# A change to a kernel

A Trainium2 kernel in Tile for eight cores. Each change is traced through the code before it is run; then its result is given, and at the end why.

## The inputs

From the reference program:

~~~python
kernel_name = 'mk_early_fusion_d1_tok_img768_r4_a8b857'
~~~

The reference program's inputs, by name, type and shape, before any split over the cores:

~~~text
x: bfloat16 [32, 224, 224, 3]
txt: bfloat16 [32, 77, 192]
L0_tok_W: bfloat16 [3840, 192]
L0_tok_b: bfloat16 [192]
L0_attn_ln_w: bfloat16 [192]
L0_attn_w_comp: bfloat16 [192, 128]
L0_attn_w_qkv: bfloat16 [128, 576]
L0_attn_w_reso: bfloat16 [128, 48]
L0_attn_qn_w: bfloat16 [16]
L0_attn_kn_w: bfloat16 [16]
L0_attn_w_outgate: bfloat16 [128, 192]
L0_attn_head_decay: bfloat16 [12]
L0_attn_temperature: bfloat16 [1]
L0_attn_w_proj: bfloat16 [192, 192]
L0_attn_memn_w: bfloat16 [192]
L0_attn_ffn_ln_w: bfloat16 [192]
L0_attn_w1: bfloat16 [192, 512]
L0_attn_w2: bfloat16 [192, 512]
L0_attn_w3: bfloat16 [512, 192]
L0_ffn_router_w: bfloat16 [8, 192]
L0_ffn_w1: bfloat16 [8, 192, 768]
L0_ffn_b1: bfloat16 [8, 768]
L0_ffn_w2: bfloat16 [8, 768, 192]
L0_ffn_b2: bfloat16 [8, 192]
~~~

## The kernel

This version passes the check below. Parts that the changes do not touch are left out, as marked.

~~~python
from contextlib import ExitStack, nullcontext
import numpy as np
import concourse.bass as bass
import concourse.tile as tile
from concourse import mybir
F32 = mybir.dt.float32
F16 = mybir.dt.float16
BF16 = mybir.dt.bfloat16
I32 = mybir.dt.int32
ALU = mybir.AluOpType
ACT = mybir.ActivationFunctionType
AX = mybir.AxisListType
ENG = mybir.EngineType
CORES = ("core_a", "core_b", "hbm")
BLOCKS = ((0, 1), (2, 3), (4, 5), (6, 7), (8,))
NB = len(BLOCKS)
ATTN_AT, ATTN_LEN = (0, 12, 35, 60, 85), (50, 60, 60, 60, 55)
MOE_AT, MOE_LEN = {0: 50, 1: 75, 4: 150}, {0: 30, 1: 30, 4: 15}
SPARSE = (2, 3)
SPARSE_AT, SPARSE_LEN = 122, 50
T0 = BLOCKS[SPARSE[0]][0]
NS = sum(len(BLOCKS[b]) for b in SPARSE)
NSLOT = (2 * 128 * NS - 8) // 128 + 8
ROW = 256
NCOL = 1152
def input_shard_spec():
    return {
        "x": (CORES, None, None, None),
        "txt": (CORES, None, None),
    }
def _constants():
    p = np.arange(128)
    ident = np.eye(128)
    causal = (p[:, None] <= p[None, :]).astype(np.float64)
    block = causal * ((p[:, None] // 32) == (p[None, :] // 32))
    km = np.zeros((128, 4, 17))
    km[p, p // 32, :] = (p % 32 < 16)[:, None]
    c16 = np.concatenate([ident, causal, block, km.reshape(128, -1)], axis=1).astype(np.float16)
    pos = np.stack([p, 128 + p, 256 + p % 32], 1)
    inv = 1.0 / 10000.0 ** (np.arange(0, 16, 2) / 16.0)
    fr = pos[:, :, None] * inv[None, None, :]
    cos = np.concatenate([np.cos(fr), np.cos(fr)], -1)
    sin = np.concatenate([-np.sin(fr), np.sin(fr)], -1)
    misc = -np.stack([(p % 16 < 8), (p % 16 >= 8)], 1).astype(np.float64)
    c32 = np.concatenate(
        [cos.reshape(128, -1), sin.reshape(128, -1), pos + 1.0, misc], axis=1
    ).astype(np.float32)
    return c16, c32
def kernel(tc: tile.TileContext, ins: dict, outs: list) -> None:
    nc = tc.nc
    out = outs[0]
    V, A, G, PE = nc.vector, nc.scalar, nc.gpsimd, nc.tensor
    c16_np, c32_np = _constants()
    c16_d = nc.inline_tensor(c16_np, name="c16_tab")
    c32_d = nc.inline_tensor(c32_np, name="c32_tab")
    def bc(ap, axis, n):
        ap = ap.unsqueeze(axis)
        shape = list(ap.shape)
        shape[axis] = n
        return ap.to_broadcast(shape)
    with (
        tc.sbuf_pool(name="const", bufs=1) as cp,
        tc.sbuf_pool(name="big", bufs=1) as bp,
        tc.tile_pool(name="dram", bufs=1, space=bass.MemoryType.DRAM) as dp_,
        tc.psum_pool(name="psa", bufs=3) as pa_pool,
        tc.psum_pool(name="psb", bufs=2) as pb_pool,
        tc.psum_pool(name="psd", bufs=1) as pd_pool,
        tc.psum_pool(name="psw", bufs=2) as pw_pool,
    ):
        def ps(dtype=F32, b=1):
            pool = pb_pool if b % 2 else pa_pool
            return pool.tile([128, 512 if dtype == F32 else 1024], dtype, name="ps_t", tag="ps")
        def ps2():
            return pw_pool.tile([128, 512], F32, name="pw_t", tag="pw")
        def psd():
            return pd_pool.tile([128, 512], F32, name="pd_t", tag="pd")
        stack = ExitStack()
        patch = ExitStack()
        xp_ = patch.enter_context(tc.sbuf_pool(name="patch", bufs=1))
        xs = xp_.tile([56, 2, 14, 384], BF16, name="xs")
        xv = ins["x"].rearrange("i (y t p) (g x) c -> (i y) t p g (x c)", y=14, t=2, g=14)
        xsv = xs[:].rearrange("q t g (p f) -> q t p g f", p=8)
        wraw = xp_.tile([128, 2, 15, 192], BF16, name="wraw")
        wv = ins["L0_tok_W"].rearrange("(t p k) d -> p t k d", t=2, p=128)
        txs = cp.tile([77, 4, 192], BF16, name="txs")
        c16 = cp.tile([128, c16_np.shape[1]], F16, name="c16")
        c32 = cp.tile([128, c32_np.shape[1]], F32, name="c32")
        wcb = cp.tile([96, 2, 128], BF16, name="wcb")
        wall = cp.tile([128, 816], BF16, name="wall")
        wpb = cp.tile([96, 2, 192], BF16, name="wpb")
        wfb = cp.tile([96, 2, 1024], BF16, name="wfb")
        w3b = cp.tile([128, 4, 192], BF16, name="w3b")
        rwb = cp.tile([8, 192], BF16, name="rwb")
        b2b = cp.tile([8, 192], BF16, name="b2b")
        m1a = bp.tile([128, 8, 768], BF16, name="m1a")
        m1b = bp.tile([128, 8, 768], BF16, name="m1b")
        m2 = bp.tile([128, 8, 6, 192], BF16, name="m2")
        nc.sync.dma_start(c16[:], c16_d[:])
        nc.scalar.dma_start(c32[:], c32_d[:])
        for p in range(8):
            (nc.sync, nc.scalar)[p % 2].dma_start(xsv[:, 0, p], xv[:, 0, p])
        nc.scalar.dma_start(wraw[:, 0], wv[:, 0])
        nc.scalar.dma_start(wraw[:, 1], wv[:, 1])
        for p in range(8):
            nc.sync.dma_start(xsv[:, 1, p], xv[:, 1, p])
# ... lines 106 to 126 left out
        causal = c16[:, 128:256]
        blockm = c16[:, 256:384]
        kvm = c16[:, 384:384 + 68]
        cosv = c32[:, 0:48].rearrange("p (s d) -> p s d", s=3)
        sinv = c32[:, 48:96].rearrange("p (s d) -> p s d", s=3)
        posv = c32[:, 96:99]
        nL, nR = (c32[:, 99 + j:100 + j] for j in range(2))
        def vec2(name, src):
            t = cp.tile([96, 2], BF16, name=name + "_b")
            nc.gpsimd.dma_start(t[:], src.rearrange("(m p) -> p m", p=96), allow_slow_non_contiguous=True)
            f = cp.tile([96, 2], F32, name=name)
            G.tensor_copy(f[:], t[:])
            return f
        tokb = vec2("tokb", ins["L0_tok_b"])
        lnw = vec2("lnw", ins["L0_attn_ln_w"])
        memw = vec2("memw", ins["L0_attn_memn_w"])
        ffw = vec2("ffw", ins["L0_attn_ffn_ln_w"])
        def bvec(name, src, n):
            t = cp.tile([128, n], BF16, name=name + "_b")
            nc.gpsimd.dma_start(t[:], src.partition_broadcast(128))
            f = cp.tile([128, n], F32, name=name)
            G.tensor_copy(f[:], t[:])
            return f
        qw = bvec("qw", ins["L0_attn_qn_w"][:], 16)
        kw = bvec("kw", ins["L0_attn_kn_w"][:], 16)
        hdec = bvec("hdec", ins["L0_attn_head_decay"][:], 12)
        temp = bvec("temp", ins["L0_attn_temperature"][:], 1)
        idb = cp.tile([128, 128], BF16, name="idb")
        V.tensor_copy(idb[:], id16)
        dummy = psd()
        def warm(rhs, n):
            with tc.high_priority(offset=-100000):
                for _ in range(n):
                    PE.matmul(dummy[:, 0:rhs.shape[-1]], lhsT=id16, rhs=rhs, start=True, stop=True)
        warm(c16[:, 0:452], 22)
        def rsqrt(y, x, n):
            xi = x.bitcast(I32)
            t = wk.tile([128, 72], I32, name="rs_t", tag="rs_t")
            y0 = wk.tile([128, 72], I32, name="rs_y", tag="rs_y")
            u = wk.tile([128, 72], F32, name="rs_u", tag="rs_u")
            V.tensor_scalar(t[:, :n], xi, 1, None, ALU.logical_shift_right)
            V.tensor_scalar(y0[:, :n], t[:, :n], -1.0, float(0x5F3759DF), ALU.mult, ALU.add)
            cur = y0[:, :n].bitcast(F32)
            for it in range(2):
                V.scalar_tensor_tensor(u[:, :n], cur, -0.5, x, ALU.mult, ALU.mult)
                V.tensor_tensor(u[:, :n], u[:, :n], cur, ALU.mult)
                nxt = y if it == 1 else cur
                V.scalar_tensor_tensor(nxt, u[:, :n], 1.5, cur, ALU.add, ALU.mult)
                cur = nxt
        w5 = wraw[:].rearrange("p t (k c) d -> p t k c d", k=5)
        fw, wL, wR, wG, cL, cR = (
            xp_.tile([128, 2, 3, 192], F16, name="w_" + n) for n in ("in", "l", "r", "g", "cl", "cr"))
        for t in range(2):
            W0, W1, W2, W3, W4 = (w5[:, t, k] for k in range(5))
            WP, WQ = (W1, W3) if t == 0 else (W2, W4)
            s12, s34, hp_ = (
                xp_.tile([128, 3, 192], F16, name="s%d" % n, tag="s%d" % n, bufs=2) for n in range(3))
            with tc.high_priority(offset=1000):
                G.tensor_tensor(hp_[:], W0, WP, ALU.add)
                G.tensor_tensor(wG[:, t], hp_[:], WQ, ALU.add)
            V.tensor_tensor(s12[:], W1, W2, ALU.add)
            V.tensor_tensor(s34[:], W3, W4, ALU.add)
            V.tensor_tensor(fw[:, t], W0, s12[:], ALU.add)
            V.tensor_tensor(fw[:, t], fw[:, t], s34[:], ALU.add)
            V.scalar_tensor_tensor(wL[:, t], s34[:], nL, fw[:, t], ALU.mult, ALU.add)
            V.scalar_tensor_tensor(wR[:, t], s12[:], nR, fw[:, t], ALU.mult, ALU.add)
            V.scalar_tensor_tensor(cL[:, t], WQ, nL, wG[:, t], ALU.mult, ALU.add)
            V.scalar_tensor_tensor(cR[:, t], WP, nR, wG[:, t], ALU.mult, ALU.add)
        xT = xp_.tile([128, 6, 14, 56], BF16, name="xT")
        for t in range(2):
            xg = xs[:, t].rearrange("q g (f c) -> q g c f", c=3)
            for c in range(3):
                pt = pw_pool.tile([128, 1024], BF16, name="pt", tag="pw")
                for g in range(14):
                    PE.transpose(pt[:, g * 56:(g + 1) * 56], xg[:, g, c], idb[0:56, 0:56])
                src = pt[:, 0:784].rearrange("p (g q) -> p g q", g=14)
                A.copy(xT[:, 3 * t + c], src)
                warm(xT[:, 3 * t + c].rearrange("p g q -> p (g q)")[:, 0:256], 6)
        hT = bp.tile([96, 2, NCOL], F16, name="hT")
        V.memset(hT[:, :, 1024:1152], 0.0)
        acc = {}
        for m in range(2):
            for hf in range(2):
                acc[m, hf] = ps(b=(2 * m + hf) // 3)
        started = set()
        def tmm(m, hf, oap, lhsT, rhs, last=False):
            st = (m, hf) not in started
            started.add((m, hf))
            PE.matmul(oap, lhsT=lhsT, rhs=rhs, start=st, stop=last, skip_group_check=True)
        for ck in range(6):
            t, c = divmod(ck, 3)
            gs = slice(1, 14) if t == 0 else slice(0, 13)
            ge = 0 if t == 0 else 13
            xv4 = xT[:, ck].rearrange("p g (i y) -> p g i y", y=14)
            last = ck == 5
            for m in range(2):
                ms = slice(96 * m, 96 * m + 96)
                a0_, a1_ = (acc[m, hf][0:96, 0:392].rearrange("p (g i y) -> p g i y", g=7, i=4) for hf in range(2))
                tmm(m, 0, a0_[:, 1:7, :, gs], fw[:, t, c, ms], xv4[:, 1:7, :, gs])
                tmm(m, 1, a1_[:, 0:6, :, gs], fw[:, t, c, ms], xv4[:, 7:13, :, gs])
                tmm(m, 0, a0_[:, 0, :, gs], wL[:, t, c, ms], xv4[:, 0, :, gs])
                tmm(m, 1, a1_[:, 6, :, gs], wR[:, t, c, ms], xv4[:, 13, :, gs])
                tmm(m, 0, a0_[:, 1:7, :, ge], wG[:, t, c, ms], xv4[:, 1:7, :, ge])
                tmm(m, 1, a1_[:, 0:6, :, ge], wG[:, t, c, ms], xv4[:, 7:13, :, ge])
                tmm(m, 0, a0_[:, 0, :, ge], cL[:, t, c, ms], xv4[:, 0, :, ge], last)
                tmm(m, 1, a1_[:, 6, :, ge], cR[:, t, c, ms], xv4[:, 13, :, ge], last)
        for m in range(2):
            hv = hT[:, m, 0:1024].rearrange("p (i t) -> p i t", i=4)[:, :, 0:196].rearrange(
                "p i (y g) -> p g i y", y=14)
            for hf in range(2):
                av = acc[m, hf][0:96, 0:392].rearrange("p (g i y) -> p g i y", g=7, i=4)
                ho = hv[:, 7 * hf:7 * hf + 7]
                if m == 0:
                    V.tensor_scalar(ho, av, tokb[:, m:m + 1], None, ALU.add)
                else:
                    A.activation(ho, av, ACT.Identity, bias=tokb[:, m:m + 1])
        tp = ps(BF16)
        tpv = tp[0:96, 0:640].rearrange("p (m i t) -> p m i t", m=2, i=4)
        for m in range(2):
# ... lines 246 to 251 left out
        wk = stack.enter_context(tc.sbuf_pool(name="work", bufs=2, reuse_waits="tile"))
        wqk = cp.tile([128, 384], BF16, name="wqk")
        G.tensor_copy(wqk[:].rearrange("p (s d h) -> p s h d", s=2, d=16),
                      wall[:, 0:384].rearrange("p (s h d) -> p s h d", s=2, h=12))
        wl = cp.tile([96, 2, 128], F16, name="wl")
        for m in range(2):
            V.tensor_scalar(wl[:, m], wcb[:, m], lnw[:, m:m + 1], 0.5, ALU.mult, ALU.mult)
        ones = cp.tile([96, 96], F16, name="ones")
        V.memset(ones[:], 1.0)
        pm = ps()
        for m in range(2):
            PE.matmul(pm[0:96, 0:128], lhsT=ones[:], rhs=wl[:, m], start=m == 0, stop=m == 1)
        wcc = cp.tile([96, 2, 128], F16, name="wcc")
        for m in range(2):
            V.scalar_tensor_tensor(wcc[:, m], pm[0:96, 0:128], -1.0 / 192.0, wl[:, m], ALU.mult, ALU.add)
        wp = cp.tile([96, 2, 192], F16, name="wp")
        wf = cp.tile([96, 2, 1024], F16, name="wf")
        for m in range(2):
            V.tensor_scalar(wp[:, m], wpb[:, m], memw[:, m:m + 1], 0.5, ALU.mult, ALU.mult)
            V.tensor_scalar(wf[:, m], wfb[:, m], ffw[:, m:m + 1], None, ALU.mult)
        rp = ps(BF16)
        PE.transpose(rp[:, 0:8], rwb[:, 0:128], idb[0:8, 0:8])
        PE.transpose(rp[0:64, 8:16], rwb[:, 128:192], idb[0:8, 0:8])
        rT = cp.tile([128, 2, 8], BF16, name="rT")
        V.tensor_copy(rT[:, 0], rp[:, 0:8])
        V.tensor_copy(rT[0:64, 1], rp[0:64, 8:16])
        ctab = cp.tile([128, 3, 2, 16, 12], F16, name="ctab")
        stab = cp.tile([128, 3, 2, 16, 12], F16, name="stab")
        for j, w in enumerate((qw, kw)):
            cw = cp.tile([128, 3, 16], F16, name="cw%d" % j)
            sw = cp.tile([128, 3, 16], F16, name="sw%d" % j)
# ... lines 283 to 287 left out
        dk = cp.tile([128, 12], F32, name="dk")
# ... lines 289 to 291 left out
        dtt = cp.tile([128, 12], F32, name="dtt")
        V.tensor_scalar(dtt[:], dk[:], -1.0, 1.0, ALU.mult, ALU.add)
        lnd = cp.tile([128, 12], F32, name="lnd")
        A.activation(lnd[:], dk[:], ACT.Ln)
        dtab = cp.tile([128, 3, 24], F32, name="dtab")
        for j in range(3):
            A.activation(dtab[:, j, 0:12], lnd[:], ACT.Exp, scale=posv[:, j:j + 1])
        dtmp = cp.tile([128, 3, 12], F32, name="dtmp")
# ... lines 300 to 302 left out
        dtb = cp.tile([128, 3, 24], BF16, name="dtb")
        V.tensor_copy(dtb[:], dtab[:])
        yTa = bp.tile([128, NCOL], F16, name="yTa")
        yTb = bp.tile([128, NCOL], F16, name="yTb")
        with tc.high_priority(offset=-1000):
            G.memset(yTb[64:128, :], 0.0)
            G.memset(yTb[64:65, :], 1.0)
        kv = bp.tile([128, 4, 2, 3, 68], BF16, name="kv")
        accs = bp.tile([128, 9, 192], F32, name="accs")
        wes = bp.tile([128, 9, 8], F32, name="wes")
        qd = bp.tile([128, 9, 24, 32], BF16, name="qd")
        vg = bp.tile([128, 9, 12, 17], F16, name="vg")
        with tc.high_priority(offset=-1000):
            G.memset(qd[:, :, :, 16:32], 0.0)
            G.memset(vg[:, :, :, 16:17], 1.0)
        res = bp.tile([128, 9, 192], BF16, name="res")
        yr = bp.tile([128, NS, ROW], F16, name="yr")
        ybuf = dp_.tile([NS * 128, ROW], F16, name="ybuf")
        obuf = dp_.tile([NSLOT * 128, 192], F32, name="obuf")
        hot = cp.tile([128, NS, 2, 8], F32, name="hot")
        rank = cp.tile([128, NS, 8], F32, name="rank")
        wk2 = cp.tile([128, NS, 2], F32, name="wk2")
        macc = cp.tile([128, NS + 1, 8], F16, name="macc")
        iti = cp.tile([128, 128], I32, name="iti")
        iota8 = cp.tile([128, 8], F32, name="iota8")
        iota128 = cp.tile([128, 128], F16, name="iota128")
        edge = cp.tile([128, NSLOT + 1], F32, name="edge")
        token = cp.tile([128, NS, 2], F32, name="token")
        slots = cp.tile([1, NSLOT], F32, name="slots")
        ones8 = cp.tile([128, 8], F32, name="ones8")
        ones128 = cp.tile([128, 128], F16, name="ones128")
        with tc.high_priority(offset=-2000):
# ... lines 335 to 341 left out
            iti2 = cp.tile([128, NS, 2], I32, name="iti2")
# ... lines 343 to 347 left out
        mhalf = cp.tile([128, 8], F32, name="mhalf")
        G.memset(mhalf[:], -0.5)
        def attn(b):
            ts = BLOCKS[b]
            TB = len(ts)
            i0 = ts[0]
            ib = slice(i0, i0 + TB)
            pb_ = slice(2, 3) if i0 == 8 else slice(0, 2)
            bcol = 128 * i0
            hx = wk.tile([128, TB, 192], F16, name="hx", tag="hx")
            hp = ps(F16, b)
            for j in range(TB):
                for m in range(2):
                    PE.transpose(hp[:, 192 * j + 96 * m:192 * j + 96 * m + 96],
                                 hT[:, m, bcol + 128 * j:bcol + 128 * j + 128], id16[0:96, 0:96])
            A.copy(hx[:].rearrange("p t d -> p (t d)"), hp[:, 0:192 * TB])
            zp = ps(b=b)
            for j in range(TB):
                for m in range(2):
                    PE.matmul(zp[:, 128 * j:128 * j + 128], lhsT=hT[:, m, bcol + 128 * j:bcol + 128 * j + 128],
                              rhs=wcc[:, m], start=m == 0, stop=m == 1, skip_group_check=True)
            st = wk.tile([128, TB, 2], F32, name="st", tag="st")
            for j in range(TB):
                s6 = wk.tile([128, 6], F32, name="s6", tag="s6", bufs=4)
                V.bn_stats(s6[:], hx[:, j])
                V.bn_aggr(st[:, j], s6[:])
            rx = wk.tile([128, 2, TB], F32, name="rx", tag="rx")
            rs = wk.tile([128, 2, TB], F32, name="rs", tag="rs")
            G.tensor_scalar(rx[:, 1], st[:, :, 1], 1.0 + 1e-6, 1e-11, ALU.mult, ALU.add)
            G.tensor_scalar(rx[:, 0], st[:, :, 1], 1e-5, None, ALU.add)
            G.tensor_tensor(rs[:], rx[:], mhalf[:, 0:2 * TB].rearrange("p (a t) -> p a t", a=2), ALU.pow)
            zh = wk.tile([128, TB, 128], F16, name="zh", tag="zh")
            V.tensor_tensor(zh[:], zp[:, 0:128 * TB].rearrange("p (t d) -> p t d", t=TB), bc(rs[:, 1], 2, 128), ALU.mult)
            tz = wk.tile([128, TB, 128], F16, name="tz", tag="tz")
            A.activation(tz[:], zh[:], ACT.Tanh)
            lat = wk.tile([128, TB, 128], F16, name="lat", tag="lat")
            V.scalar_tensor_tensor(lat[:], tz[:], 1.0, zh[:], ALU.add, ALU.mult)
            xa = wk.tile([128, TB, 192], F16, name="xa", tag="xa")
            for j in range(TB):
                G.tensor_scalar(xa[:, j], hx[:, j], st[:, j, 0:1], rs[:, 0, j:j + 1], ALU.subtract, ALU.mult)
            G.tensor_tensor(accs[:, ib], hx[:], xa[:], ALU.add)
            yield
            lp = ps(F16, b)
            for j in range(TB):
                PE.transpose(lp[:, 128 * j:128 * j + 128], lat[:, j], id16)
            latT = wk.tile([128, 128 * TB], F16, name="latT", tag="latT")
            A.copy(latT[:], lp[:, 0:128 * TB])
            qk = wk.tile([128, TB, 2, 16, 12], F16, name="qk", tag="qk", bufs=1)
            ssq = wk.tile([128, TB, 24], F32, name="ssq", tag="ssq")
            tg = wk.tile([128, TB, 240], F16, name="tg", tag="tg")
            sog = wk.tile([128, TB, 192], F16, name="sog", tag="sog")
            vt = wk.tile([128, TB, 192], F16, name="vt", tag="vt")
            for j in range(TB):
                lj = latT[:, 128 * j:128 * j + 128]
                q_ps = ps(b=b)
                PE.matmul(q_ps[:, 0:384], lhsT=lj, rhs=wqk[:], start=True, stop=True)
                sq = wk.tile([128, 2, 16, 12], F32, name="sq", tag="sq")
                A.activation(sq[:].rearrange("p s d h -> p (s d h)"), q_ps[:, 0:384], ACT.Square, scale=0.25)
                A.copy(qk[:, j].rearrange("p s d h -> p (s d h)"), q_ps[:, 0:384])
                V.tensor_reduce(ssq[:, j].rearrange("p (s h) -> p s h", s=2), sq[:].rearrange("p s d h -> p s h d"), AX.X,
                                ALU.add)
                v_ps = ps(b=b)
                PE.matmul(v_ps[:, 0:432], lhsT=lj, rhs=wall[:, 384:816], start=True, stop=True)
                A.activation(tg[:, j], v_ps[:, 192:432], ACT.Tanh, scale=0.5)
                A.copy(vt[:, j], v_ps[:, 0:192])
                V.scalar_tensor_tensor(sog[:, j], tg[:, j, 0:192], 1.0, v_ps[:, 192:384], ALU.add, ALU.mult)
                yield
            rq = wk.tile([128, TB * 24], F16, name="rq", tag="rq")
            V.tensor_scalar(ssq[:], ssq[:], 1e-6, None, ALU.add)
            rsqrt(rq[:], ssq[:].rearrange("p t h -> p (t h)"), 24 * TB)
            th = tg[:, :, 192:240].rearrange("p t (h c) -> p t h c", c=4)
            dph = wk.tile([128, TB, 12], F32, name="dph", tag="dph")
            a0 = wk.tile([128, TB, 12], F32, name="a0", tag="a0")
            a1 = wk.tile([128, TB, 12], F32, name="a1", tag="a1")
            gate = wk.tile([128, TB, 12], F32, name="gate", tag="gate")
            G.tensor_tensor(dph[:], th[:, :, :, 1], th[:, :, :, 3], ALU.subtract)
            G.tensor_scalar(a0[:], th[:, :, :, 0], 0.5, 0.5, ALU.mult, ALU.add)
            G.tensor_scalar(a1[:], th[:, :, :, 2], 0.5, 0.5, ALU.mult, ALU.add)
            G.tensor_tensor(a0[:], a0[:], a1[:], ALU.mult)
            qn = wk.tile([128, 2 * TB, 16, 12], F16, name="qn", tag="qn")
            q4 = qk[:].rearrange("p t s d h -> p (t s) d h")
            V.tensor_tensor(qn[:], q4, bc(rq[:].rearrange("p (s h) -> p s h", h=12), 2, 16), ALU.mult)
            t1 = wk.tile([128, 2 * TB, 16, 12], F16, name="t1", tag="t1")
            t2 = wk.tile([128, 2 * TB, 16, 12], F16, name="t2", tag="t2")
# ... lines 432 to 458 left out
            on = wk.tile([128, TB, 192], F16, name="on", tag="on")
            so = wk.tile([128, TB], F32, name="so", tag="so")
            yield
            for j, i in enumerate(ts):
                tq, tk = ps(BF16, b), ps(BF16, b)
                for c in range(3):
                    PE.transpose(tq[:, 128 * c:128 * c + 128], qd[:, i, 4 * c:4 * c + 4].rearrange("p h d -> p (h d)"),
# ... lines 466 to 468 left out
                qT = wk.tile([128, 3, 128], BF16, name="qT", tag="qT")
                kT = wk.tile([128, 3, 128], BF16, name="kT", tag="kT")
                A.copy(qT[:].rearrange("p c t -> p (c t)"), tq[:, 0:384])
                V.tensor_copy(kT[:].rearrange("p c t -> p (c t)"), tk[:, 0:384])
                S = wk.tile([128, 4, 3, 128], BF16, name="S", tag="S")
                mk = blockm if i == 8 else causal
                for r in range(4):
                    sp = ps(b=b)
                    rows = slice(32 * r, 32 * r + 32)
                    for c in range(3):
# ... lines 479 to 481 left out
                    if r % 2 == 0 or i == 8:
                        V.tensor_tensor(S[:, r], sv, bc(mk, 1, 3), ALU.mult)
                    else:
                        A.copy(S[:, r], sv)
                        G.affine_select(S[:, r], S[:, r], pattern=[[0, 3], [1, 128]], compare_op=ALU.is_ge, fill=0.0,
                                        base=0, channel_multiplier=-1)
                yield
                op = ps(b=b)
                first = True
                if i == 8:
# ... lines 492 to 506 left out
                if i < 8:
                    im, half = divmod(i, 2)
                    kp = ps(b=b)
                    srcs = [i] if half == 0 else [i - 1, i]
                    for n, s in enumerate(srcs):
                        for c in range(3):
# ... lines 513 to 519 left out
                den = wk.tile([128, 12], F32, name="den", tag="den")
# ... lines 521 to 523 left out
                junk = wk.tile([128, 192], F16, name="junk", tag="junk")
                A.activation(junk[:], on[:, j], ACT.Square, scale=float(192.0 ** -0.5), accum_out=so[:, j:j + 1])
                yield
            ro = wk.tile([128, TB], F32, name="ro", tag="ro")
            G.tensor_scalar(so[:], so[:], 1e-6, None, ALU.add)
            G.tensor_tensor(ro[:], so[:], mhalf[:, 0:TB], ALU.pow)
            ot = ps(F16, b)
            for j in range(TB):
                for m in range(2):
                    PE.transpose(ot[0:96, 128 * (TB * m + j):128 * (TB * m + j) + 128], on[:, j, 96 * m:96 * m + 96], id16)
            oT = wk.tile([96, 2, 128 * TB], F16, name="oT", tag="oT")
            A.copy(oT[:].rearrange("p m t -> p (m t)"), ot[0:96, 0:256 * TB])
            x1 = wk.tile([128, TB, 192], F32, name="x1", tag="x1", bufs=1)
            so2 = wk.tile([128, TB], F32, name="so2", tag="so2")
            for j, i in enumerate(ts):
                ap_ = ps(b=b)
                for m in range(2):
                    PE.matmul(ap_[:, 0:192], lhsT=oT[:, m, 128 * j:128 * j + 128], rhs=wp[:, m], start=m == 0, stop=m == 1)
                at = wk.tile([128, 192], F32, name="at", tag="at")
                V.scalar_tensor_tensor(at[:], ap_[:, 0:192], ro[:, j:j + 1], sog[:, j], ALU.mult, ALU.mult)
                V.tensor_tensor(x1[:, j], at[:], xa[:, j], ALU.add)
                G.tensor_tensor(accs[:, i], at[:], accs[:, i], ALU.add)
                junk2 = wk.tile([128, 192], F16, name="junk2", tag="junk")
                A.activation(junk2[:], x1[:, j], ACT.Square, scale=float(192.0 ** -0.5), accum_out=so2[:, j:j + 1])
            yield
            ro2 = wk.tile([128, TB], F32, name="ro2", tag="ro2")
            G.tensor_scalar(so2[:], so2[:], 1e-6, None, ALU.add)
            G.tensor_tensor(ro2[:], so2[:], mhalf[:, 0:TB], ALU.pow)
            xn = wk.tile([128, TB, 192], F16, name="xn", tag="xn")
            for j in range(TB):
                V.tensor_scalar(xn[:, j], x1[:, j], ro2[:, j:j + 1], None, ALU.mult)
            xt = ps(F16, b)
            for j in range(TB):
                for m in range(2):
                    PE.transpose(xt[0:96, 128 * (TB * m + j):128 * (TB * m + j) + 128], xn[:, j, 96 * m:96 * m + 96], id16)
            xnT = wk.tile([96, 2, 128 * TB], F16, name="xnT", tag="xnT")
# ... lines 560 to 562 left out
            gT = wk.tile([128, 4, nt], F16, name="gT", tag="gT", bufs=1)
            for fc in range(4):
                pa, pb = ps(b=b), ps(b=b)
                for m in range(2):
                    PE.matmul(pa[:, 0:nt], lhsT=wf[:, m, 128 * fc:128 * fc + 128], rhs=xnT[:, m],
# ... lines 568 to 571 left out
                sa = wk.tile([128, nt], F16, name="sa", tag="sa")
# ... lines 573 to 576 left out
            mv = wk.tile([128, TB, 2], F32, name="mv", tag="mv")
            for j, i in enumerate(ts):
                fp = ps(b=b)
                for fc in range(4):
                    PE.matmul(fp[:, 0:192], lhsT=gT[:, fc, 128 * j:128 * j + 128], rhs=w3b[:, fc],
                              start=fc == 0, stop=fc == 3)
                V.scalar_tensor_tensor(accs[:, i], fp[:, 0:192], 0.5, accs[:, i], ALU.mult, ALU.add)
                s6 = wk.tile([128, 6], F32, name="s6b", tag="s6", bufs=4)
# ... lines 585 to 587 left out
            rv = wk.tile([128, TB], F32, name="rv", tag="rv")
# ... lines 589 to 594 left out
            else:
                y = wk.tile([128, TB, 192], F16, name="y", tag="y")
# ... lines 597 to 600 left out
            bs = slice(bcol, bcol + nt)
            yp = ps(F16, b)
            for j in range(TB):
                PE.transpose(yp[:, 128 * j:128 * j + 128], y[:, j, 0:128], id16)
# ... lines 605 to 607 left out
            yield
            lg = ps(b=b)
            for j in range(TB):
                cs = slice(bcol + 128 * j, bcol + 128 * j + 128)
# ... lines 612 to 615 left out
            ls = wk.tile([128, TB, 8], F32, name="ls", tag="ls")
            mx = wk.tile([128, TB, 8], F32, name="mx", tag="mx")
# ... lines 618 to 621 left out
            if not sparse:
                nb = wk.tile([128, TB], F32, name="nb", tag="nb")
                tw = wk.tile([128, TB, 8], F32, name="tw", tag="tw")
# ... lines 625 to 627 left out
                ge = wk.tile([128, TB, 8], F32, name="ge", tag="ge")
# ... lines 629 to 631 left out
            else:
                ix = wk.tile([128, TB, 8], mybir.dt.uint32, name="ix", tag="ix")
                for j in range(TB):
                    V.max_index(ix[:, j], mx[:, j], ls[:, j])
                ixf = wk.tile([128, TB, 2], F32, name="ixf", tag="ixf")
# ... lines 637 to 639 left out
                both = wk.tile([128, TB, 8], F16, name="both", tag="both")
                V.tensor_tensor(both[:], hot[:, js, 0], hot[:, js, 1], ALU.add)
                rk = ps(b=b)
                for j in range(TB):
                    n = i0 - T0 + j
# ... lines 645 to 650 left out
                dm = wk.tile([128, TB, 1], F32, name="dm", tag="dm")
# ... lines 652 to 655 left out
                w2_ = wk.tile([128, TB, 8], F32, name="w2_", tag="w2_")
# ... lines 657 to 659 left out
            w16 = wk.tile([128, TB, 8], F16, name="w16", tag="w16")
            V.tensor_copy(w16[:], w8)
            wt = ps(F16, b)
            for j in range(TB):
                PE.transpose(wt[0:8, 128 * j:128 * j + 128], w16[:, j], id16)
            wT = wk.tile([8, nt], F16, name="wT", tag="wT")
            A.copy(wT[:], wt[0:8, 0:nt])
            for j, i in enumerate(ts):
                bpm = ps(b=b)
                PE.matmul(bpm[:, 0:192], lhsT=wT[:, 128 * j:128 * j + 128], rhs=b2b[:], start=True, stop=True)
                bw = wk.tile([128, 192], F32, name="bw", tag="at")
                A.copy(bw[:], bpm[:, 0:192])
                G.tensor_tensor(accs[:, i], bw[:], accs[:, i], ALU.add)
            yield
        def moe(b):
            ts = BLOCKS[b]
            nt = 128 * len(ts)
            bs = slice(128 * ts[0], 128 * ts[0] + nt)
            hh = {}
            def up(e, k):
                if k == 0:
                    hh[e] = wk.tile([128, 6, nt], BF16, name="hh", tag="hh")
                w = ps2()
                for s in range(2):
                    fs = slice(256 * k + 128 * s, 256 * k + 128 * s + 128)
                    wo = w[:, nt * s:nt * s + nt]
                    PE.matmul(wo, lhsT=m1a[:, e, fs], rhs=yTa[:, bs], start=True, stop=False, skip_group_check=True)
                    PE.matmul(wo, lhsT=m1b[:, e, fs], rhs=yTb[:, bs], start=False, stop=True, skip_group_check=True)
                A.activation(hh[e][:, 2 * k:2 * k + 2].rearrange("p s t -> p (s t)"), w[:, 0:2 * nt], ACT.Gelu)
            def down(e, j):
                i = ts[j]
                dp = psd()
                for f in range(6):
                    PE.matmul(dp[:, 0:192], lhsT=hh[e][:, f, 128 * j:128 * j + 128], rhs=m2[:, e, f],
                              start=f == 0, stop=f == 5)
                dst = accs[:, i] if e < 7 else res[:, i]
                V.scalar_tensor_tensor(dst, dp[:, 0:192], wes[:, i, e:e + 1], accs[:, i], ALU.mult, ALU.add)
            for k in range(3):
                up(0, k)
                yield
            for e in range(8):
                for k in range(3):
                    if e < 7:
                        up(e + 1, k)
                    if k < len(ts):
                        down(e, k)
                    yield
        def experts():
            cn = ps(b=1)
            PE.matmul(cn[:, 0:8], lhsT=ones128[:], rhs=macc[:, NS], start=True, stop=True)
            full = wk.tile([128, 8, NS], F32, name="full", tag="full", bufs=1)
            V.tensor_tensor(full[:], bc(cn[:, 0:8], 2, NS), bc(edge[:, 0:NS], 1, 8), ALU.is_gt)
            nt_ = wk.tile([128, 3, 8], F32, name="nt_", tag="nt_", bufs=1)
            V.tensor_reduce(nt_[:, 0], full[:], AX.X, ALU.add)
            V.tensor_tensor_scan(nt_[:, 1], ones8[:], nt_[:, 0], 0.0, ALU.mult, ALU.add)
            V.tensor_tensor(nt_[:, 2], nt_[:, 1], nt_[:, 0], ALU.subtract)
            V.tensor_scalar(nt_[:, 2], nt_[:, 2], 128.0, -1.0, ALU.mult, ALU.add)
            at_ = wk.tile([128, NS, 8], F32, name="at_", tag="at_", bufs=1)
            V.tensor_tensor(at_[:], rank[:], bc(nt_[:, 2], 1, NS), ALU.add)
            pick = wk.tile([128, NS, 2, 8], F32, name="pick", tag="pick", bufs=1)
            V.tensor_tensor(pick[:], hot[:], bc(at_[:], 2, 2), ALU.mult)
            row = wk.tile([128, NS * 2], F32, name="row", tag="row", bufs=1)
            V.tensor_reduce(row[:], pick[:].rearrange("p t k e -> p (t k) e"), AX.X, ALU.add)
            ge_ = wk.tile([128, 2 * NS, NSLOT + 1], F32, name="ge_", tag="ge_", bufs=1)
            V.tensor_tensor(ge_[:], bc(row[:], 2, NSLOT + 1), bc(edge[:], 1, 2 * NS), ALU.is_ge)
            hi = wk.tile([128, 2 * NS], F32, name="hi", tag="hi", bufs=1)
            V.tensor_reduce(hi[:], ge_[:, :, 1:NSLOT + 1], AX.X, ALU.add)
            lo = wk.tile([128, 2 * NS], F32, name="lo", tag="lo", bufs=1)
            V.scalar_tensor_tensor(lo[:], hi[:], -128.0, row[:], ALU.mult, ALU.add)
            G.tensor_tensor(ge_[:, :, 0:NSLOT], ge_[:, :, 0:NSLOT], ge_[:, :, 1:NSLOT + 1], ALU.subtract)
            tb = wk.tile([128, 2 * NS, NSLOT], F16, name="tb", tag="tb", bufs=1)
            G.tensor_tensor(tb[:], ge_[:, :, 0:NSLOT], bc(token[:].rearrange("p t k -> p (t k)"), 2, NSLOT), ALU.mult)
            tab = ps(b=1)
            for n in range(2 * NS):
                oh = wk.tile([128, 128], F16, name="oh", tag="oh", bufs=4)
                V.tensor_scalar(oh[:], iota128[:], lo[:, n:n + 1], None, ALU.is_equal)
                PE.matmul(tab[:, 0:NSLOT], lhsT=oh[:], rhs=tb[:, n], start=n == 0, stop=n == 2 * NS - 1)
            who = wk.tile([128, NSLOT], mybir.dt.uint32, name="who", tag="who", bufs=1)
            V.tensor_copy(who[:], tab[:, 0:NSLOT])
            past = wk.tile([1, NSLOT, 8], F32, name="past", tag="past", bufs=1)
            V.tensor_tensor(past[:], bc(slots[:], 2, 8), bc(nt_[0:1, 1], 1, NSLOT), ALU.is_ge)
            ex_ = wk.tile([1, NSLOT], F32, name="ex_", tag="ex_", bufs=1)
            V.tensor_reduce(ex_[:], past[:], AX.X, ALU.add)
            wi = wk.tile([1, NSLOT], I32, name="wi", tag="wi", bufs=1)
            V.tensor_scalar(wi[:], ex_[:], 7.0, None, ALU.min)
            rowi = wk.tile([128, NS * 2], mybir.dt.uint32, name="rowi", tag="rowi", bufs=1)
            V.tensor_copy(rowi[:], row[:])
            st_ = {}
            def load(s):
                yg = wk.tile([128, ROW], F16, name="yg", tag="yg", bufs=5)
                G.indirect_dma_start(yg[:], None, ybuf[:], bass.IndirectOffsetOnAxis(who[:, s:s + 1], 0))
                st_[s] = [yg]
            def up(s, hf):
                if hf == 0:
                    yg = st_[s][0]
                    tp_ = ps(F16, 1)
                    for m in range(2):
                        PE.transpose(tp_[:, 128 * m:128 * m + 128], yg[:, 128 * m:128 * m + 128], id16)
                    yt = wk.tile([128, 2, 128], F16, name="yt", tag="yt")
                    V.tensor_copy(yt[:].rearrange("p m t -> p (m t)"), tp_[:, 0:256])
                    h_ = wk.tile([128, 6, 128], BF16, name="hs", tag="hs")
                    e = nc.tensor.value_load(wi[0:1, s:s + 1], min_val=0, max_val=7)
                    st_[s] += [yt, h_, e]
                yg, yt, h_, e = st_[s]
                w = ps2()
                for c in range(3):
                    fs = slice(384 * hf + 128 * c, 384 * hf + 128 * c + 128)
                    wo = w[:, 128 * c:128 * c + 128]
                    for m, mt in enumerate((m1a, m1b)):
                        PE.matmul(wo, lhsT=mt[:, bass.ds(e, 1), fs].rearrange("p o f -> p (o f)"), rhs=yt[:, m],
                                  start=m == 0, stop=m == 1, skip_group_check=True)
                A.activation(h_[:, 3 * hf:3 * hf + 3].rearrange("p s t -> p (s t)"), w[:, 0:384], ACT.Gelu)
            def down(s):
                yg, yt, h_, e = st_.pop(s)
                dp = psd()
                for f in range(6):
                    PE.matmul(dp[:, 0:192], lhsT=h_[:, f],
                              rhs=m2[:, bass.ds(e, 1), f].rearrange("p o d -> p (o d)"), start=f == 0, stop=f == 5)
                og = wk.tile([128, 192], F32, name="og", tag="og", bufs=3)
                V.tensor_copy(og[:], dp[:, 0:192])
                nc.sync.dma_start(obuf[128 * s:128 * s + 128], og[:])
            for s in range(3):
                load(s)
            yield
            for s in range(NSLOT + 1):
                if s + 3 < NSLOT:
                    load(s + 3)
                for hf in range(2):
                    if s < NSLOT:
                        up(s, hf)
                    if hf == 0 and s > 0:
                        down(s - 1)
                    yield
            ob = wk.tile([128, NS, 2, 192], F32, name="ob", tag="ob", bufs=1)
            for j in range(NS):
                for k in range(2):
                    G.indirect_dma_start(ob[:, j, k], None, obuf[:],
                                         bass.IndirectOffsetOnAxis(rowi[:, 2 * j + k:2 * j + k + 1], 0))
            for j in range(NS):
                i = T0 + j
                V.scalar_tensor_tensor(ob[:, j, 0], ob[:, j, 0], wk2[:, j, 0:1], accs[:, i], ALU.mult, ALU.add)
                V.scalar_tensor_tensor(res[:, i], ob[:, j, 1], wk2[:, j, 1:2], ob[:, j, 0], ALU.mult, ALU.add)
            yield
        groups = [list(range(8))]
        ov = out.rearrange("(r i) t d -> t r i d", i=4)
        def finish(b):
            ts = BLOCKS[b]
            n = len(ts)
            ev = wk.tile([128, 8, n * 192], BF16, name="ev", tag="ev", bufs=1)
            with tc.collective(replica_groups=groups, shared_outs=[ev[:]], sems=1) as cc:
                (recv,) = cc.sems
                inc = cc.remote_dma_broadcast_einops(
# ... lines 812 to 814 left out
            for j, i in enumerate(ts):
                if i < 8:
                    im, half = divmod(i, 2)
                    nc.sync.dma_start(ov[128 * half:128 * half + 128, :, im], ev[:, :, 192 * j:192 * j + 192])
                else:
                    for im in range(4):
                        (nc.sync, nc.scalar)[im % 2].dma_start(ov[256:273, :, im], ev[32 * im:32 * im + 17, :, 192 * j:192 * j + 192])
        plan = []
        for b in range(NB):
            plan.append((ATTN_AT[b], 0, (), attn(b), ATTN_LEN[b] / 22.0, -b))
            if b not in SPARSE:
                plan.append((MOE_AT[b], 1, (b,), moe(b), MOE_LEN[b] / 27.0, 1))
        plan.append((SPARSE_AT, 1, SPARSE, experts(), SPARSE_LEN / (2.0 * NSLOT + 4), 1))
        while plan:
            plan.sort(key=lambda q: q[:3])
            t, kind, done, gen, dt, pr = plan.pop(0)
            with tc.high_priority(offset=2000) if pr == 0 else nullcontext():
                step = next(gen, "end")
            if step == "end":
# ... lines 834 to 839 left out
~~~

## The check

Each version is built for the chip and then run in the instruction-level simulator with its race detector on. The run must end, and the outputs must be finite and agree with the reference within bounds. A version can fail by a data race, a semaphore race, a deadlock, NaN or inf, wrong values, a read of memory that it has not written, or a refusal by the build. The simulator fills memory that was never written with NaN and refuses most reads of bytes that still belong to an earlier tile. Tile gives a tile its slot at its first write; tiles of one tag take their slots in the order in which the code first writes them, while other ready work may be reordered; a deadlock over slots is found when the kernel is built. The race detector takes semaphore waits and drains, with what follows from them, as order. Queue order serves between TensorE's matmuls and transposes, except in the row-tile case below; on another engine it does not order a compute instruction's write after an earlier compute instruction's read, whatever the distance. It also counts as data races, when nothing orders them, two engines on one PSUM bank and 32-partition quadrant, reads included; two matmuls from different row tiles of one tiling mode into one bank and quadrant; and two Pool instructions in which different Q7 cores both read or both write the same 16 partitions, the cores being counted from each operand's start partition. A wait on an engine's compute instruction covers its earlier compute instructions. Most reads of SBUF or PSUM bytes last written under another tensor's name are refused, padding included.

## Change 1, to the kernel above

~~~diff
--- before.py
+++ after.py
@@ -14,10 +14,10 @@
 CORES = ("core_a", "core_b", "hbm")
 BLOCKS = ((0, 1), (2, 3), (4, 5), (6, 7), (8,))
 NB = len(BLOCKS)
-ATTN_AT, ATTN_LEN = (0, 12, 35, 60, 85), (50, 60, 60, 60, 55)
-MOE_AT, MOE_LEN = {0: 50, 1: 75, 4: 150}, {0: 30, 1: 30, 4: 15}
+ATTN_AT, ATTN_LEN = (0, 20, 40, 60, 80), (60, 60, 60, 60, 55)
+MOE_AT, MOE_LEN = {0: 60, 1: 86, 4: 150}, {0: 25, 1: 30, 4: 15}
 SPARSE = (2, 3)
-SPARSE_AT, SPARSE_LEN = 122, 50
+SPARSE_AT, SPARSE_LEN = 122, 40
 T0 = BLOCKS[SPARSE[0]][0]
 NS = sum(len(BLOCKS[b]) for b in SPARSE)
 NSLOT = (2 * 128 * NS - 8) // 128 + 8
@@ -62,18 +62,16 @@
         tc.sbuf_pool(name="const", bufs=1) as cp,
         tc.sbuf_pool(name="big", bufs=1) as bp,
         tc.tile_pool(name="dram", bufs=1, space=bass.MemoryType.DRAM) as dp_,
-        tc.psum_pool(name="psa", bufs=3) as pa_pool,
+        tc.psum_pool(name="psa", bufs=2) as pa_pool,
         tc.psum_pool(name="psb", bufs=2) as pb_pool,
-        tc.psum_pool(name="psd", bufs=1) as pd_pool,
+        tc.psum_pool(name="psc", bufs=2) as pc_pool,
         tc.psum_pool(name="psw", bufs=2) as pw_pool,
     ):
         def ps(dtype=F32, b=1):
-            pool = pb_pool if b % 2 else pa_pool
+            pool = (pa_pool, pb_pool, pc_pool)[b % 3]
             return pool.tile([128, 512 if dtype == F32 else 1024], dtype, name="ps_t", tag="ps")
         def ps2():
             return pw_pool.tile([128, 512], F32, name="pw_t", tag="pw")
-        def psd():
-            return pd_pool.tile([128, 512], F32, name="pd_t", tag="pd")
         stack = ExitStack()
         patch = ExitStack()
         xp_ = patch.enter_context(tc.sbuf_pool(name="patch", bufs=1))
@@ -153,7 +151,7 @@
         temp = bvec("temp", ins["L0_attn_temperature"][:], 1)
         idb = cp.tile([128, 128], BF16, name="idb")
         V.tensor_copy(idb[:], id16)
-        dummy = psd()
+        dummy = ps(b=2)
         def warm(rhs, n):
             with tc.high_priority(offset=-100000):
                 for _ in range(n):
@@ -207,7 +205,7 @@
         acc = {}
         for m in range(2):
             for hf in range(2):
-                acc[m, hf] = ps(b=(2 * m + hf) // 3)
+                acc[m, hf] = ps(b=m)
         started = set()
         def tmm(m, hf, oap, lhsT, rhs, last=False):
             st = (m, hf) not in started
@@ -382,7 +380,7 @@
             A.activation(tz[:], zh[:], ACT.Tanh)
             lat = wk.tile([128, TB, 128], F16, name="lat", tag="lat")
             V.scalar_tensor_tensor(lat[:], tz[:], 1.0, zh[:], ALU.add, ALU.mult)
-            xa = wk.tile([128, TB, 192], F16, name="xa", tag="xa")
+            xa = wk.tile([128, TB, 192], F16, name="xa", tag="xa", bufs=3)
             for j in range(TB):
                 G.tensor_scalar(xa[:, j], hx[:, j], st[:, j, 0:1], rs[:, 0, j:j + 1], ALU.subtract, ALU.mult)
             G.tensor_tensor(accs[:, ib], hx[:], xa[:], ALU.add)
@@ -395,7 +393,7 @@
             qk = wk.tile([128, TB, 2, 16, 12], F16, name="qk", tag="qk", bufs=1)
             ssq = wk.tile([128, TB, 24], F32, name="ssq", tag="ssq")
             tg = wk.tile([128, TB, 240], F16, name="tg", tag="tg")
-            sog = wk.tile([128, TB, 192], F16, name="sog", tag="sog")
+            sog = wk.tile([128, TB, 192], F16, name="sog", tag="sog", bufs=3)
             vt = wk.tile([128, TB, 192], F16, name="vt", tag="vt")
             for j in range(TB):
                 lj = latT[:, 128 * j:128 * j + 128]
@@ -688,7 +686,7 @@
                 A.activation(hh[e][:, 2 * k:2 * k + 2].rearrange("p s t -> p (s t)"), w[:, 0:2 * nt], ACT.Gelu)
             def down(e, j):
                 i = ts[j]
-                dp = psd()
+                dp = ps2()
                 for f in range(6):
                     PE.matmul(dp[:, 0:192], lhsT=hh[e][:, f, 128 * j:128 * j + 128], rhs=m2[:, e, f],
                               start=f == 0, stop=f == 5)
@@ -705,7 +703,7 @@
                         down(e, k)
                     yield
         def experts():
-            cn = ps(b=1)
+            cn = ps(b=0)
             PE.matmul(cn[:, 0:8], lhsT=ones128[:], rhs=macc[:, NS], start=True, stop=True)
             full = wk.tile([128, 8, NS], F32, name="full", tag="full", bufs=1)
             V.tensor_tensor(full[:], bc(cn[:, 0:8], 2, NS), bc(edge[:, 0:NS], 1, 8), ALU.is_gt)
@@ -729,7 +727,7 @@
             G.tensor_tensor(ge_[:, :, 0:NSLOT], ge_[:, :, 0:NSLOT], ge_[:, :, 1:NSLOT + 1], ALU.subtract)
             tb = wk.tile([128, 2 * NS, NSLOT], F16, name="tb", tag="tb", bufs=1)
             G.tensor_tensor(tb[:], ge_[:, :, 0:NSLOT], bc(token[:].rearrange("p t k -> p (t k)"), 2, NSLOT), ALU.mult)
-            tab = ps(b=1)
+            tab = ps(b=0)
             for n in range(2 * NS):
                 oh = wk.tile([128, 128], F16, name="oh", tag="oh", bufs=4)
                 V.tensor_scalar(oh[:], iota128[:], lo[:, n:n + 1], None, ALU.is_equal)
@@ -752,7 +750,7 @@
             def up(s, hf):
                 if hf == 0:
                     yg = st_[s][0]
-                    tp_ = ps(F16, 1)
+                    tp_ = ps(F16, 0)
                     for m in range(2):
                         PE.transpose(tp_[:, 128 * m:128 * m + 128], yg[:, 128 * m:128 * m + 128], id16)
                     yt = wk.tile([128, 2, 128], F16, name="yt", tag="yt")
@@ -771,7 +769,7 @@
                 A.activation(h_[:, 3 * hf:3 * hf + 3].rearrange("p s t -> p (s t)"), w[:, 0:384], ACT.Gelu)
             def down(s):
                 yg, yt, h_, e = st_.pop(s)
-                dp = psd()
+                dp = ps(b=2)
                 for f in range(6):
                     PE.matmul(dp[:, 0:192], lhsT=h_[:, f],
                               rhs=m2[:, bass.ds(e, 1), f].rearrange("p o d -> p (o d)"), start=f == 0, stop=f == 5)
~~~

### Trace

1. The diff in order.
- `ATTN_AT`, `ATTN_LEN`, `MOE_AT`, `MOE_LEN` and `SPARSE_LEN` change the order in which the generators emit code.
- `psa` goes from 3 to 2 buffers, `psd` goes away and `psc` (2) appears; `psb` and `psw` keep 2.
- `ps` picks its pool by `b % 3`.
- `dummy` moves to `psc`, and `acc[m, hf]` to pool m.
- `xa` and `sog` go from 2 to 3 buffers.
- The dense `down` takes `ps2()`. In `experts`, `cn`, `tab` and `tp_` take `psa`, and `dp` takes `psc`.

2. PSUM space. Each tile is 512 fp32 or 1024 two-byte elements, which is 2 KiB or one bank. The pools need 2+2+2+2 = 8 banks; before it was 3+2+1+2 = 8. The Trainium skill gives 8 banks per partition, so they fit exactly.

3. SBUF space. `xa` and `sog` are `[128, TB, 192]` F16, 768 bytes at TB=2. One more buffer each adds 1536 bytes per partition. The total cannot be formed with lines left out, and the growth is small.

4. Set-up tiles. `acc[0,0]` and `acc[0,1]` fill `psa`; `acc[1,0]` and `acc[1,1]` fill `psb`. Does a third tile land on either while they accumulate? The next `psb` tile is `tp = ps(BF16)`, written after the `ho` loop that reads the accumulators. Then come `pm` and `rp`, and the next `psa` tile is `hp` of block 0. Each waits on readers that stand earlier in the code. Each accumulator owns its bank, so one `start=True` cannot clear another's bits.

5. `dummy`. It is the first tile of `psc`, written by `warm(c16[:, 0:452], 22)` and last by `warm` in the `xT` loop. Could it pin a slot against block 2? Its printed writes need only `c16` and `xT`, neither of which comes from a `psc` tile, so it is released. Until then one slot remains, and a waiting tile of block 2 waits on nothing that depends on it. That closes.

6. Attention on two slots. The blocks map 0→psa, 1→psb, 2→psc, 3→psa, 4→psb. Do any steps need three tiles at once?
- `q_ps` and `v_ps` are two, and the next j's tile waits on printed readers.
- `tq` and `tk` are two, both copied to SBUF before `sp`.
- `op` with `kp` is two.
- `pa` with `pb` per `fc` is two.

Blocks 1 and 3 already ran these paths on a two-slot pool, the sparse routing included. Block 4 (`i == 8`) moves from three slots to two, and lines 492 to 506 of its path are left out; the printed part shows one `op`. No printed PSUM tile stays live over a `yield`, so interleaving blocks in a pool forms no printed cycle over that pool's slots alone.

7. SBUF tags under the new times. Blocks start 20 apart with dt = 60/22 = 2.73, about 7.3 steps. A third block starts 40/2.73 = 14.7 steps after the first. Which tags stay live long? `xa` runs from the first step and `sog` from the second, both to `x1`. If `x1` came after step 14, two buffers could leave block 2's `xa` waiting for block 0, with block 0 queued behind block 2 in a common tag. Three buffers move the requirement to block 3 at t=60, when 22 steps of block 0 are spent. `on` and `so` last a few steps on the printed code and overlap at most two blocks.

8. Tags with one buffer. `qk` is written in the q/v steps and read in the step after them. `x1` crosses one `yield`, then `xn` reads it. The former closest start was 12 apart; now it is 20. For blocks 3 and 4, counting printed yields, `x1` falls near 60+8·2.73 = 81.8 and 80+5·2.5 = 92.5. Hidden yields shift both. No collision for `qk` or `x1`.

9. Does block 4 read `kv` before block 3 has written it? The offset shrinks from 25 to 20. On printed yields block 3's last `kp` step (i=7) is step 7, t = 79.1, and block 4's `op` step is step 4, t = 90. Equal hidden yields h before the loop give 79.1+2.73h against 90+2.5h, still ordered for any plausible h. Yields inside the hidden loop lines could narrow this; none is printed.

10. Dense experts. Block 0's nominal end is 60 and its `moe` starts at 60, with kind 0 sorted first on a tie; the former figures were 50 and 50. Block 1 ends by 80 against 86, block 4 by 135 against 150. `moe(0)` has 3+24 = 27 yields and ends by 85, before `moe(1)` at 86, so their `hh` tiles do not mix. In one step `up` takes a `pw` slot released by `Gelu`, and `down` takes one released by its `scalar_tensor_tensor`. Two slots serve both, and none stays open over a yield.

11. Sparse experts. NSLOT = 1016//128+8 = 15 and dt = 40/34 = 1.18. They start at 122 against block 3's nominal 120, so `macc[:, NS]`, `hot` and `rank` precede `cn` in code. `tab` holds one `psa` bank for 16 matmuls whose `oh` comes from SBUF. First trip: `tp_` in `psa`, `w` in `psw`. Middle: `dp` in `psc`, copied to `og`. Last: `down(14)`. Block 4 on `psb` shares none of these, and `moe(4)` from 150 shares only `psw`, within steps.

12. Finishing order. 33 yields end the sparse part near 160.8, before `moe(4)` at 165; formerly it was 170.5. Thus `finish(2)` and `finish(3)` may precede `finish(4)`. All cores build the same order; `ev` has one buffer, and the printed output DMAs read it in turn. Lines 812–814 and 834–839 are left out.

13. Operands. The new PSUM tiles are written by TensorE and, `dummy` apart, read by VectorE or ScalarE, never by Pool, and every range read is the one written. The two engines meet in a bank only through a matmul result.

14. Weighing. The riskiest new access is block 4's read of `kv` 20 units after block 3 starts; the printed step times, 79 against 90, order it. The next is `xa` held by three blocks, closed by `bufs=3`. What remains lies in left-out lines. The forecast is a pass.

Verdict before the run: it passes the check (chance of passing: 77 in 100).

### Result

The version passed the check.

## Why change 1 passed

A near version deadlocked:

~~~text
concourse.bass_interp.DeadlockException: Deadlock detected!
Tile hh_2261 (needed by I-2267, InstActivation from kernel.py::686) is waiting for a slot of tag 'hh' (without tag= or offset=, a tile's tag is its name) of pool 'work' (bufs=2); all of that tag's slots are held by hh_2103, hh_2229.
Tile pw_t_2331 (needed by I-2332, InstMatmult from kernel.py::691) is waiting for a slot of tag 'pw' of pool 'psw' (bufs=2); all of that tag's slots are held by pw_t_2262, pw_t_2325.
[cut]
~~~

From that version to this one:

~~~diff
--- before.py
+++ after.py
@@ -16,5 +16,5 @@
 NB = len(BLOCKS)
 ATTN_AT, ATTN_LEN = (0, 20, 40, 60, 80), (60, 60, 60, 60, 55)
-MOE_AT, MOE_LEN = {0: 60, 1: 85, 4: 150}, {0: 40, 1: 40, 4: 15}
+MOE_AT, MOE_LEN = {0: 60, 1: 86, 4: 150}, {0: 25, 1: 30, 4: 15}
 SPARSE = (2, 3)
 SPARSE_AT, SPARSE_LEN = 122, 40
~~~

The weak spot is the dense `down`, which now takes `dp = ps2()`, the two-slot `pw` tag that `up` also uses; the former `psd()` is gone. One `moe` already holds both `hh` slots: `up(e + 1, k)` writes the next tile while `down(e, k)` still reads the last. So, with `down` in `pw`, an overlap of two `moe` generators that leaves an `hh` tile waiting for a later `down` can close a cycle.

The line that prevents it is `MOE_AT, MOE_LEN = {0: 60, 1: 86, 4: 150}, {0: 25, 1: 30, 4: 15}`: nominally `moe(0)` runs from 60 to 85 and `moe(1)` starts at 86. In the near version `moe(0)` ran from 60 to 100 and `moe(1)` started at 85.

The message shows the result. The Gelu activation into `hh_2261` waits while `hh_2103` and `hh_2229` hold the slots, likely one per generator. `pw_t_2262` likely is its input and cannot be released. `pw_t_2331` is needed by a matmul at 691, which is the one in `down`, and finds `pw_t_2262` and `pw_t_2325` in its way. That `down` likely would have freed an `hh` slot.

The earlier kernel overlapped nominally too (50 to 80 against 75), but by the nominal times only over the tail of `moe(0)`: its `down(6, 1)` at 74.4 comes before the first `hh` tile of `moe(1)` at 75, and its `down(7, 1)` at 77.8 before the second at 78.3. No `hh` tile there waited on a later `down`, and `down` also had its own bank in `psd`. The slot rule comes from the check's text and the message. The step that advances the time is in left-out lines.

On a chip. No chip run of this version is shown, and a pass in the simulator leaves that open.

The trace in hindsight. Step 10 decided it: 27 yields, `moe(0)` over by 85, `moe(1)` at 86, no mixing of `hh`. It did not say that moving `down` from `psd` to `psw` is what makes this separation matter, and step 14 ranked `kv` and `xa` as the risks instead.

Step 11 is false in "for 16 matmuls": NS is 4, so `range(2 * NS)` gives 8. Step 12 is false in "33 yields end the sparse part near 160.8": `experts` has 1 + 32 + 1 = 34 yields; 160.8 is where its last section is emitted, and it ends nominally at 162.

The pass settles, for the simulator, the doubts about two-slot pools, `kv` order and finishing order. Steps 6, 8, 9 and 12 rested partly on left-out lines.

To carry over. When a consumer's PSUM tile is moved into the pool of the producer that feeds it, check whether two generators sharing the producer's SBUF tag can overlap in the emission schedule. If they can, the consumer that would free the SBUF slot may wait for a PSUM slot held by a producer waiting for that same SBUF slot.
